# A change to a kernel

A Trainium2 kernel in raw Bass. Each change is traced through the code before it is run; then its result is given, and at the end why.

## The inputs

From the reference program:

~~~python
kernel_name = 'mk_prb_d4_jaxref_r8_d48a6e'
~~~

The reference program's inputs, by name, type and shape:

~~~text
L0_attn_x: float32 [4, 512, 128]
L0_attn_Wq: float32 [128, 128]
L0_attn_Wk: float32 [128, 128]
L0_attn_Wv: float32 [128, 128]
L0_attn_Wo: float32 [128, 128]
L0_attn_W_down_kv: float32 [128, 32]
L0_attn_W_up_k: float32 [32, 128]
L0_attn_W_up_v: float32 [32, 128]
L0_ffn_U1: float32 [128, 32]
L0_ffn_V1: float32 [32, 512]
L0_ffn_b1: float32 [512]
L0_ffn_U2: float32 [512, 32]
L0_ffn_V2: float32 [32, 128]
L0_ffn_b2: float32 [128]
L1_attn_u: float32 [128]
L1_attn_W: float32 [384, 128]
L1_attn_b: float32 [384]
L1_attn_gamma: float32 [128]
L1_attn_beta: float32 [128]
L1_ffn_w_gate: float32 [352, 128]
L1_ffn_w_up: float32 [352, 128]
L1_ffn_w_down: float32 [128, 352]
L2_attn_basis_q: float32 [32, 128]
L2_attn_phase_q: float32 [128, 32]
L2_attn_amp_q: float32 [128, 32]
L2_attn_basis_k: float32 [32, 128]
L2_attn_phase_k: float32 [128, 32]
L2_attn_amp_k: float32 [128, 32]
L2_attn_basis_v: float32 [32, 128]
L2_attn_phase_v: float32 [128, 32]
L2_attn_amp_v: float32 [128, 32]
L2_attn_basis_o: float32 [32, 128]
L2_attn_phase_o: float32 [128, 32]
L2_attn_amp_o: float32 [128, 32]
L2_ffn_router_w: float32 [128, 32]
L2_ffn_w_gate: float32 [32, 128, 96]
L2_ffn_w_up: float32 [32, 128, 96]
L2_ffn_w_down: float32 [32, 96, 128]
L2_ffn_sh_gate: float32 [128, 256]
L2_ffn_sh_up: float32 [128, 256]
L2_ffn_sh_down: float32 [256, 128]
L2_ffn_sh_gate_w: float32 [128, 1]
L3_attn_wq: float32 [128, 128]
L3_attn_bq: float32 [128]
L3_attn_wk: float32 [128, 128]
L3_attn_bk: float32 [128]
L3_attn_wv: float32 [128, 128]
L3_attn_bv: float32 [128]
L3_attn_wo: float32 [128, 128]
L3_attn_bo: float32 [128]
L3_attn_rot_cos: float32 [512, 4]
L3_attn_rot_sin: float32 [512, 4]
L3_ffn_Wg: float32 [128, 16]
L3_ffn_W1: float32 [16, 128, 256]
L3_ffn_b1: float32 [16, 256]
L3_ffn_W11: float32 [16, 128, 256]
L3_ffn_b11: float32 [16, 256]
L3_ffn_W2: float32 [16, 256, 128]
L3_ffn_b2: float32 [16, 128]
L3_ffn_Ws1: float32 [128, 512]
L3_ffn_bs1: float32 [512]
L3_ffn_Ws11: float32 [128, 512]
L3_ffn_bs11: float32 [512]
L3_ffn_Ws2: float32 [512, 128]
L3_ffn_bs2: float32 [128]
~~~

## The kernel

This version passes the check below. Parts that the changes do not touch are left out, as marked.

~~~python
import numpy as np
from contextlib import ExitStack
import concourse.bass as bass
from concourse import mybir
F32 = mybir.dt.float32
BF16 = mybir.dt.bfloat16
I32 = mybir.dt.int32
ALU = mybir.AluOpType
ACT = mybir.ActivationFunctionType
AX = mybir.AxisListType
NB, S, D = 4, 512, 128
NT = NB * S // 128
# ... lines 13 to 19 left out
        self.value, self.after = 0, {}
    def up(self, *event):
        self.value += self.by
        self.after[event] = self.value
        return self.sem, self.by
    def mark(self, *event):
        self.after[event] = self.value
# ... lines 27 to 44 left out
def build(nc, ctx, T, out):
    def sb(name, shape, dt=F32):
        return ctx.enter_context(nc.sbuf_tensor(name, shape, dt))
    signals = []
    def signal(name, by=1):
        signals.append(Signal(ctx.enter_context(nc.semaphore(name)), by))
# ... lines 51 to 53 left out
    X = sb("X", [128, NT, D])
# ... lines 55 to 57 left out
    RA = sb("RA", [128, 22528])
    RB = sb("RB", [128, 13824])
    PR = [RA[:, 12288 + 2048 * i:12288 + 2048 * i + 2048].rearrange("p (a k) -> p a k", a=4) for i in range(5)]
    identb = sb("identb", [128, 128], BF16)
    nmx = sb("nmx", [128, 3, 16])
# ... lines 63 to 91 left out
    PS = ctx.enter_context(nc.psum_tensor("PS", [128, 8, 512], F32))
    bank = [PS[:, i, :] for i in range(8)]
# ... lines 94 to 135 left out
    XMs.append(QK[:, 0, :].rearrange("p (n d) -> p n d", n=4))
# ... lines 137 to 192 left out
    PT0 = ([RB[:, 4096 + 2048 * i:4096 + 2048 * i + 2048].rearrange("p (a k) -> p a k", a=4) for i in range(4)] + PR[3:5]
# ... lines 194 to 208 left out
    FF_P, GATE_P, HID, XTURN, HTURN, DOWN = (signal("pe_" + n) for n in ("ff", "gate", "hid", "xturn", "hturn", "down"))
    LN, XT_V, CLIP, ROWMAX, MISC_V, PARTS_V, FIN, XW = (signal("dve_" + n) for n in ("ln", "xt", "clip", "rowmax", "misc", "parts", "fin", "x"))
    FF_V, GATE_V, SCAN, CARRY, ROUTE, GATED, YO_V, COMB = (signal("dve_" + n) for n in ("ff", "gate", "scan", "carry", "route", "gated", "yo", "comb"))
    SQ, XT_A, EXP, EVAC, MISC_A, FF_A, GATE_A, TANH, ROUTE_A = (signal("act_" + n) for n in ("sqrt", "xt", "exp", "evac", "misc", "ff", "gate", "tanh", "route"))
# ... lines 213 to 222 left out
    def early3():
        todo = {29: [("w3", 0)], 31: [("rope", 0)], 32: [("rope", 1)]}
        for b, n in enumerate(READY3):
            for i, name in enumerate(("stats", "scaled", "features")):
                todo.setdefault(n + i, []).append((name, b))
        n = READY3[0] + 3
        todo.setdefault(n, []).extend([("prep", 0, 0), ("prep", 0, 1)])
        for i in range(4):
            todo.setdefault(n + 1 + i // 2, []).append(("split", i))
        todo.setdefault(n + 1, []).append(("prep", 0, 3))
        return todo
    def beside(layer):
        lag = LAG
        todo = {}
        if layer == 0:
            for g in range(16):
                n = VALUES0[g, 3]
                todo.setdefault(n, []).append(("out4", g))
                todo.setdefault(n + 1, []).append(("divide", g))
                if g % 4 == 3:
                    for i, name in enumerate(("otok", "proj", "add")):
                        todo.setdefault(n + 2 + i, []).append((name, g // 4))
            for b in range(1, 4):
                for i, n in enumerate(PREP0):
                    todo.setdefault(16 * (b - 1) + n, []).append(("prep", b, i))
            return todo
        for g in range(16):
# ... lines 250 to 252 left out
            if g % 4 == 3:
                last = ("otok", "proj", "add") if layer != 2 else ("otok", "proj", "proj2", "add")
                for i, name in enumerate(last):
                    todo.setdefault(n + 2 + i, []).append((name, g // 4))
        for g in range(16):
            todo.setdefault(4 * g + 3, []).append(("max", g))
            todo.setdefault(4 * g + 4, []).append(("maxrow", g))
        for b in range(1, 4):
            for i in range(prep_steps[layer]):
                n = 16 * (b - 1) + 1 + i
                if i == prep_steps[layer] - 1:
                    n = 16 * (b - 1) + 1 + lag
                todo.setdefault(n, []).append(("prep", b, i))
        return todo
    def at(layer, k):
        return (layer, k) if k >= 0 else (layer - 1, k + 64)
    def group(layer, g):
        return (layer, g) if g >= 0 else (layer - 1, g + 16)
    early = early3()
    prep_steps = {0: 5, 2: 4, 3: 4}
    side = {layer: beside(layer) for layer in (0, 2, 3)}
    shared = ([(n, s2gu, 256, [s2d[:, c, :] for c in range(2)], None) for n in range(16)],
              [(n, w3gu[:, 16 + s_, :], 256, [w3d[:, 32 + 2 * s_ + c, :] for c in range(2)], 16 + s_) for n in range(16) for s_ in range(2)])
    topk, ntiles, nexps, ffs, dn0s, groups = (4, 2), (NT2, NT3), (32, 16), (96, 256), (6656, 9216), (2, 1)
# ... lines 277 to 290 stand in the diff
            steps += [[]] if lx or i < 22 else [[], []]
        return steps
    def spread(steps, first, rate):
        slots, credit, at = {}, 0.0, 0
        for n in range(first, STEPS):
            for i in range(4):
                credit += rate
                while credit >= 1.0:
                    credit -= 1.0
                    slots.setdefault((n, i), []).extend(steps[at] if at < len(steps) else [])
                    at += 1
        return slots, [t for s in steps[at:] for t in s]
    plan = {2: spread(expert_steps(0), 14, 2.05), 3: spread(expert_steps(1), 27, 2.25)}
    assert not plan[2][1]
    LOGITS, ROUTE_FROM, GATE_AT, EXP_AT, RANK_AT, RANK_DONE, SCATTER_FROM, LOAD_FROM = (0, 2), 3, 4, 18, 24, 26, 37, 45
    ROUTE_LATE = {2: 0, 3: 4 * (READY3[3] + 3 - LEAD)}
    def both(step, beside_step, early_step, rest):
        for n in range(LEAD + STEPS):
            now = [(layer, m) for layer, m in ((2, n), (3, n - LEAD)) if 0 <= m < STEPS]
            for i in range(4):
                for layer, m in now:
                    step(layer, m, i)
            for first in (True, False):
                for layer, m in now:
                    beside_step(layer, m, first)
            for task in early.get(n, ()):
                early_step(*task)
        for task in plan[3][1]:
            rest(1, task)
    between = {}
    def place(t, *tasks):
        between.setdefault(t, []).extend(tasks)
    for i in range(6):
        for s_ in range(10):
            place(10 * i + s_, ("w", i, s_))
# ... lines 326 to 332 left out
    place(82, ("tanh", 0))
    place(84, ("tanh", 1))
# ... lines 335 to 341 left out
    for pair in range(8):
        n, t = 2 * pair, 100 + 36 * pair
        if pair:
# ... lines 345 to 348 left out
            place(t + 4, ("tanh", n + 1))
        if pair < 7:
            for s_ in range(10):
                place(t + s_, ("x", n + 2, s_))
            place(t + 10, ("xt", n + 2))
            place(t + 15, ("xtc", n + 2), ("mm", n + 2))
            place(t + 23, ("tanh", n + 2))
            place(t + 25, ("mm", n + 3))
        for s_ in range(12):
            place(t + 10 + s_, ("h", n, s_))
            place(t + 22 + s_, ("h", n + 1, s_))
        place(t + 22, ("ht", n))
        place(t + 26, ("htc", n))
        place(t + 34, ("ht", n + 1))
    place(400, ("htc", 15))
    place(402, ("dn", 3))
# ... lines 365 to 371 stand in the diff
        def turned(bk, sources):
            for j, s in enumerate(sources):
                ins = e.transpose(bank[bk][0:s.shape[-1], j * 128:j * 128 + s.shape[0]], s, ident[0:s.shape[0], 0:s.shape[0]])
            return ins
        def mm(o, l, r, first=True, last=True):
            return e.matmul(o, l, r, start=first, stop=last)
        def to_features(layer, which=range(4)):
            pe.wait_ge(WQK0, "all")
            for i in which:
                claim(4 + i)
                pe.wait_ge(LN, "out", layer, 4 * i + 3)
                turned(4 + i, [XN[:, 4 * i + j, :] for j in range(4)]).then_inc(*XT_P.up(layer, i))
                free[4 + i] = [(XT_A if i % 2 else XT_V, layer, i)]
# ... lines 385 to 393 stand in the diff
            elif name == "prep":
                prep3(0, *more)
            elif name == "w3":
                claim(7)
                pe.wait_ge(W3A, "all")
                turned(7, [W4[:, i, :] for i in range(4)]).then_inc(*MISC.up("w3"))
                free[7] = [(MISC_V, "w3")]
        def wait_xt(layer, b):
            pe.wait_ge(XT_A if b % 2 else XT_V, layer, b)
        def prep0_first():
            wait_xt(0, 0)
            pe.wait_ge(MISC_V, "wkv")
            mm(bank[0], W4[:, 1, :], XT[:, bs(0)]).then_inc(*MISC.up("kv", 0))
            free[0] = [(MISC_A, "kv", 0)]
            mm(bank[1], W4[:, 0, :], XT[:, bs(0)]).then_inc(*MISC.up("q", 0, 0))
            free[1] = [(MISC_A, "q", 0, 0)]
# ... lines 410 to 420 left out
        def prep0(b, i):
            claim(7)
# ... lines 423 to 440 left out
        def prep2(b, i):
            claim(7)
            if i == 0:
                wait_xt(2, b)
                pe.wait_ge(MISC_A, "baT")
                mm(bank[7][0:96, :], baT2[:, 0:96], XT[:, bs(b)]).then_inc(*MISC.up("res", b))
                free[7] = [(MISC_A, "res", b)]
            elif i == 1:
                mm(bank[7], wT2[0:32, :], resT[0:32, :]).then_inc(*MISC.up("q", 2, b))
                free[7] = [(MISC_A, "q", 2, b)]
            elif i == 2:
                mm(bank[7], wT2[32:64, :], resT[32:64, :]).then_inc(*MISC.up("k", 2, b))
                free[7] = [(MISC_A, "k", 2, b)]
            else:
                for j in range(4):
                    ins = mm(bank[7][:, 128 * j:128 * j + 128], resT[64:96, 128 * j:128 * j + 128], wT2[64:96, :])
                ins.then_inc(*MISC.up("v", 2, b))
                free[7] = [(MISC_V, "v", 2, b)]
# ... lines 459 to 464 stand in the diff
                pe.wait_ge(SET, "ones")
                mm(bank[bk], wr3[:, i, :], XT[:, bs(b)], True, False)
                for h in (0, 256):
                    ins = mm(bank[bk][:, h:h + 256], br3[:, 128 * i:128 * i + 128], ones[:, :], False, h > 0)
                ins.then_inc(*MISC.up("qk"[i], 3, b))
                free[bk] = [(MISC_A, "qk"[i], 3, b)]
            elif i == 3:
                for j in range(4):
                    o = bank[bk][:, 128 * j:128 * j + 128]
                    mm(o, XT[:, 512 * b + 128 * j:512 * b + 128 * j + 128], wT3[:, 0, :], True, False)
# ... lines 475 to 480 stand in the diff
            turned(7, [fin[:, 128 * j:128 * j + 128] for j in range(4)]).then_inc(*MISC.up("x", layer, b))
            free[7] = [(XW, "x", layer, b)]
        def aside(layer, task):
            name, g, *more = task
            if name == "prep":
                (prep0, None, prep2, prep3)[layer](g, *more)
            elif name == "divide":
                claim(7)
                pe.wait_ge(MISC_A, "out4", layer, g)
                turned(7, [OT4[:, 128 * j:128 * j + 128] for j in range(4)]).then_inc(*MISC.up("out", layer, g))
                free[7] = [(MISC_V, "out", layer, g)]
            elif name == "otok":
                claim(7)
                turned(7, [Otok[:, j, :] for j in range(4)]).then_inc(*MISC.up("otok", layer, g))
                free[7] = [(MISC_A, "otf", layer, g)]
            elif name == "proj":
                claim(7)
# ... lines 498 to 508 left out
            elif name == "proj2":
                claim(7)
# ... lines 511 to 514 left out
            elif name == "maxrow":
                claim(7)
                pe.wait_ge(ROWMAX, "split", layer, g)
# ... lines 518 to 520 left out
        def value(layer, k, kt):
# ... lines 522 to 524 left out
            if kt == 0:
                claim(bk)
# ... lines 527 to 529 left out
                if layer:
                    pe.wait_ge(EXP, layer, 4 * g + 3, 3)
            if layer == 0:
                pe.wait_ge(EVAC, 0, 4 * g + 3, kt)
            for j in range(4):
                n = 4 * g + j
                ins = mm(bank[bk][32 * j:32 * j + 32, :], Vs[:, g // 4 % 2, kt, 9 * (n % 16):9 * (n % 16) + 32],
                         (PR[(n + 64 * (layer - 2)) % 5] if layer else PT0[n % 7])[:, kt, :], kt == 0, kt == 3)
# ... lines 538 to 540 left out
        def feed0():
            claim(0)
# ... lines 543 to 545 left out
            for c in range(4):
                claim(1 + c)
# ... lines 548 to 550 left out
        def feed0_out():
            claim(5)
# ... lines 553 to 555 left out
            ins.then_inc(*FF_P.up("down", 0))
            free[5] = [(FF_V, "down", 0)]
            claim(6)
            pe.wait_ge(FF_V, "down", 0)
            mm(bank[6], V2, low[:, 2, :]).then_inc(*FF_P.up("out", 0))
            free[6] = [(FF_V, "out", 0)]
        def feed0_beside(b, i):
            if i == 5:
                return
            claim(7)
# ... lines 566 to 573 left out
            elif i == 6:
# ... lines 575 to 577 left out
                ins.then_inc(*FF_P.up("down", b))
                free[7] = [(FF_A, "down", b)]
# ... lines 580 to 582 left out
        def attention0():
            for n in range(64 + 10):
                s, h, k = (n // 4) % 4, n % 4, n - TURN0
                for u in range(2):
                    if n < 64:
                        pe.wait_ge(STACK[s], 0, n // 4)
                        for qt in (2 * u, 2 * u + 1):
                            claim(qt)
# ... lines 591 to 593 left out
                    if 0 <= k < 64:
                        for kt in (2 * u, 2 * u + 1):
                            bk = 4 + kt % 2
                            claim(bk)
                            pe.wait_ge(EXP, 0, k, 3)
                            turned(bk, [Y[k % 4][:, qt, 128 * kt:128 * kt + 128] for qt in range(4)]).then_inc(*TURN.up(k, kt))
                            free[bk] = [(EVAC, 0, k, kt)]
                    if u == 0 and n in FEED0:
                        feed0_beside(*FEED0[n])
                if n == 65:
                    claim(0)
                    pe.wait_ge(W1, "all")
                    turned(0, [Wl1[:, c, :] for c in range(3)]).then_inc(*GATE_P.up("w"))
                    free[0] = [(GATE_A, "w")]
                for (g, kt), at in VALUES0.items():
                    if at == n:
                        value(0, g, kt)
                for task in side[0].get(n, ()):
                    aside(0, task)
        def logits(lx, layer, half):
            w, ncol, bk = (rw, wg3)[lx], (33, 16)[lx], 2 + half
            for b in range(4):
# ... lines 616 to 628 stand in the diff
            pe.wait_ge(SET, "oneb")
# ... lines 630 to 636 stand in the diff
            nsh, G, f, XGT = len(shared[lx]), groups[lx], ffs[lx], XGTs[lx]
            if name == "hidden":
                i = task[1]
                bk = 3 + i % 2
                claim(bk)
                if i == 0:
                    pe.wait_ge((W2S, W3S)[lx], "all")
                    if lx:
                        pe.wait_ge(B3DN, "all")
                        pe.wait_ge(B2DN, "all")
                        pe.wait_ge(BIAS_P, "sel")
                if i < nsh:
                    n, wgu, f, down, be = shared[lx][i]
                    ins = mm(bank[bk][:, 0:2 * f], XT[:, 128 * n:128 * n + 128], wgu, True, lx == 0)
                    if lx:
                        ins = mm(bank[bk][:, 0:2 * f], SELB[:, 128 * be:128 * be + 128], BI[:, :], False, True)
                else:
                    pe.wait_ge((W2, W3)[lx], "all")
                    pe.wait_ge(XG_A, lx, i)
                    for g in range(G):
                        r = G * (i - nsh) + g
                        o = bank[bk][:, 2 * f * g:2 * f * g + 2 * f]
                        if not pe.dry:
                            ins = mm(o, XGT[:, i % 2, 128 * g:128 * g + 128], RB[:, bass.ds(rows[r][0], 2 * f)], True, lx == 0)
                            if lx:
                                ins = mm(o, SELB[:, bass.ds(rows[r][2], 128)], BI[:, :], False, True)
# ... lines 663 to 666 left out
            elif name == "turned":
                i = task[1]
                claim(2)
                pe.wait_ge(ROUTE, "te", lx)
                for g in range(G):
                    r = G * (i - nsh) + g
                    if not pe.dry:
                        v = nc.values_load(TE[0:1, r:r + 1], engines=[mybir.EngineType.PE], min_val=0, max_val=nexps[lx] - 1,
                                           skip_runtime_bounds_check_because="a count of experts, cut to the last one on the chip")
                        rows[r] = (e.snap(v * (2 * f)), e.snap(v * (128 * ((f + 127) // 128)) + dn0s[lx]), e.snap(v * 128) if lx else None)
                    pe.wait_ge(XGIN[r // 2 % 3], lx, r // 2)
                    ins = e.transpose(bank[2][:, 128 * g:128 * g + 128], XG[:, r // 2 % 3, r % 2, :], ident[:, :])
                ins.then_inc(*XTURN.up(lx, i))
                free[2] = [(XG_A, lx, i)]
            elif name == "hturned":
                i = task[1]
                G, f = (1, shared[lx][i][2]) if i < nsh else (G, f)
                m = min(f, 128)
                claim(2)
                pe.wait_ge(GATED, lx, i)
                for c in range(G * (f // m)):
                    ins = e.transpose(bank[2][0:m, 128 * c:128 * c + 128], HB[:, i % 2, m * c:m * c + m], ident[:, :])
                ins.then_inc(*HTURN.up(lx, i))
# ... lines 690 to 703 stand in the diff
                        mm(o, SELB[:, 128 * be:128 * be + 128], B2, True, False)
                    elif lx and not pe.dry:
                        mm(o, SELB[:, bass.ds(rows[r][2], 128)], B2, True, False)
                    for c in range(nc_):
                        lhs = HT[0:m, i % 2, nc_ * g + c, :]
                        if i < nsh:
                            ins = mm(o, lhs, shared[lx][i][3][c], c == 0 and lx == 0, c == nc_ - 1)
                        elif pe.dry:
                            ins = e
# ... lines 713 to 719 stand in the diff
                s, h = (n // 4) % 4, n % 4
                bk = (6, 0)[i % 2]
                claim(bk)
                pe.wait_ge(STACK[s], layer, n // 4)
                mm(bank[bk], stk[0:72, s, 0, h, 128 * i:128 * i + 128], stk[0:72, s, 1, h, :]).then_inc(*SCORE.up(layer, "max", n, i))
                free[bk] = [(ROWMAX, layer, n, i)]
            if 0 <= k < 64:
                s, h = (k // 4) % 4, k % 4
                bk = (1, 5)[i % 2]
                claim(bk)
                pe.wait_ge(MAXROW[k // 4 % 2], layer, k // 4)
                mm(bank[bk], stk[0:75, s, 1, h, 128 * i:128 * i + 128], stk[0:75, s, 0, h, :]).then_inc(*SCORE.up(layer, "w", k, i))
                free[bk] = [(EXP, layer, k, i)]
            value(layer, k, i)
            if at_ in LOGITS:
                logits(lx, layer, LOGITS.index(at_))
            if at_ == RANK_AT:
                ranks(lx, layer)
            for task in plan[layer][0].get((n, i), ()):
                expert_step(lx, task)
        def beside_step(layer, n, first):
            for task in side[layer].get(n, ()):
                if first == (task[0] == "out4"):
                    aside(layer, task)
        to_features(0, (0,))
        prep0_first()
        feed0()
        to_features(0, (1, 2, 3))
# ... lines 748 to 750 left out
        def tokens1(b):
            claim(4 + b)
            pe.wait_ge(LN, "out2", 4 * b + 3)
            turned(4 + b, [XMs[b][:, j, :] for j in range(4)]).then_inc(*XT_P.up(1, b))
            free[4 + b] = [(XT_V, 1, b)]
        def gates1(b):
            for c in range(3):
                claim(c)
# ... lines 759 to 769 left out
        def feed1(task):
            name = task[0]
            if name == "wave_t":
                claim(6)
                pe.wait_ge(FF_V, "wave", 9)
                turned(6, [am[:, 0:96], am[:, 96:128], bas[0:96, 0, :], bas[0:32, 1, :]]).then_inc(*MISC.up("wT"))
                free[6] = [(MISC_A, "baT")]
            elif name == "wt":
                i = task[1]
                claim(0)
                pe.wait_ge(FF_V, "w", 5, 9)
                if i < 2:
                    turned(0, [(wg_r, wu_r)[i][:, c, :] for c in range(3)]).then_inc(*FF_P.up("wt", i))
                else:
                    turned(0, [wd_r[:, 128 * c:128 * c + (128 if c < 2 else 96)] for c in range(3)]).then_inc(*FF_P.up("wt", i))
                free[0] = [(FF_A, "wt", i)]
            elif name == "xt":
                n = task[1]
                claim(7)
                pe.wait_ge(FF_V, "x", n, 9)
                turned(7, [xq[:, n, :], xq[:, n + 1, :]]).then_inc(*FF_P.up("xt", n))
                free[7] = [(FF_A, "xt", n)]
            elif name == "mm":
                n = task[1]
                u = n % 2
                claim(u)
# ... lines 796 to 798 left out
                claim(2 + u)
                mm(bank[2 + u][:, 0:352], xqT[:, 128 * (n % 4):128 * (n % 4) + 128], wuT).then_inc(*FF_P.up("up", n))
                free[u], free[2 + u] = [(FF_V, "h", n, 0)], [(FF_V, "h", n, 1)]
            elif name == "ht":
                n = task[1]
                u = n % 2
                claim(4 + u)
                pe.wait_ge(FF_V, "h", n, 11)
                turned(4 + u, [hq[:, u, 128 * c:128 * c + (128 if c < 2 else 96)] for c in range(3)]).then_inc(*FF_P.up("ht", n))
                free[4 + u] = [(FF_A, "ht", n)]
            elif name == "dn":
                b = task[1]
                claim(6)
# ... lines 812 to 826 left out
    def dve_program(dve):
# ... lines 828 to 845 left out
        def x_last(n):
            if n in written:
                dve.wait_ge(XW, *written[n])
        def to_features(layer, which=(0, 2)):
# ... lines 850 to 880 left out
        def back_to_x(layer, b):
# ... lines 882 to 885 left out
            xv = X[:, 4 * b:4 * b + 4, :].rearrange("p n d -> p (n d)")
            e.tensor_tensor(xv, bank[7], xv, ALU.add).then_inc(*XW.up("x", layer, b))
        def aside(layer, task):
# ... lines 889 to 924 left out
            elif name == "max":
                m, k = nmx[:, (g + layer - 2) % 3, :], ms[:, g % 2, :]
                dve.wait_last(ROWMAX)
                if layer == 3 or g >= 2:
                    dve.wait_ge(MISC, "maxrow", *group(layer, g - 2))
                e.tensor_copy(k[:, 0:16], m).then_inc(*ROWMAX.up())
                dve.wait_last(ROWMAX)
                e.tensor_tensor(mr[:, :], m, k[:, 0:16], ALU.subtract).then_inc(*ROWMAX.up())
                dve.wait_last(ROWMAX)
                e.tensor_copy(k[:, 16:32], mr[:, :]).then_inc(*ROWMAX.up())
                dve.wait_last(ROWMAX)
                e.tensor_tensor(k[:, 32:48], mr[:, :], k[:, 16:32], ALU.subtract).then_inc(*ROWMAX.up("split", layer, g))
# ... lines 937 to 952 left out
        def tokens1(tiles):
            dve.wait_last(XW)
            stats1(lambda n: X[:, n, :], tiles, 1)
            yield
            dve.wait_last(FIN)
            scaled1(lambda n: X[:, n, :], lambda n: XN[:, n, :], tiles, 1, "out1")
# ... lines 959 to 985 left out
        def routing(lx, layer):
            ne, k, ncol, ntile = nexps[lx], topk[lx], (33, 16)[lx], ntiles[lx]
# ... lines 988 to 992 left out
            def up(*event):
                return ROUTE.up(*event)
# ... lines 995 to 998 left out
            if ncol > ne:
                dve.wait_last(ROUTE)
                e.tensor_copy(E[:, :, ne], L[:, :, ne]).then_inc(*up("gate"))
                yield
            dve.wait_last(ROUTE)
            e.memset(L[:, :, ne:ne + ex], NEG).then_inc(*up())
            yield
            dve.wait_last(ROUTE)
# ... lines 1007 to 1009 left out
            dve.wait_last(ROUTE)
            e.memset(M8[:, :, k:8], NEG).then_inc(*up())
            yield
            dve.wait_last(ROUTE)
# ... lines 1014 to 1016 left out
            dve.wait_last(ROUTE)
            e.tensor_tensor(M[:, :, 0:ne], L[:, :, 0:ne], M[:, :, 0:ne], ALU.not_equal).then_inc(*up())
            yield
            dve.wait_last(ROUTE)
# ... lines 1021 to 1028 left out
            for n in range(16):
                dve.wait_last(ROUTE)
# ... lines 1031 to 1035 left out
            dve.wait_ge(MISC, "count", layer)
            e.tensor_scalar(til, bank[3][:, 0:ne], 1.0 / 128.0, 0.49609375, ALU.mult, ALU.add).then_inc(*up("count", lx))
            yield
            dve.wait_last(ROUTE)
            e.tensor_scalar(til, til, MAGIC, None, ALU.add).then_inc(*up())
            yield
            dve.wait_last(ROUTE)
# ... lines 1043 to 1046 left out
            dve.wait_last(ROUTE)
            e.tensor_tensor_scan(inc, on_, til, 0.0, ALU.mult, ALU.add).then_inc(*up())
            yield
            dve.wait_last(ROUTE)
            e.tensor_tensor(bas_, inc, til, ALU.subtract).then_inc(*up())
            yield
            dve.wait_last(ROUTE)
            e.tensor_scalar(bas_, bas_, 128.0, 1.0, ALU.mult, ALU.add).then_inc(*up())
            yield
            dve.wait_last(ROUTE)
            vs = VS[:, 0:16 * ne].rearrange("p (n e) -> p n e", e=ne)
            e.tensor_tensor(vs, bank[2][:, 0:16 * ne].rearrange("p (n e) -> p n e", e=ne), bas_.unsqueeze(1).broadcast_to([128, 16, ne]), ALU.add).then_inc(*up("rank", lx))
            yield
            dve.wait_last(ROUTE)
            e.tensor_tensor(vs, vs, m3, ALU.mult).then_inc(*up())
            yield
            dve.wait_last(ROUTE)
# ... lines 1064 to 1066 left out
            dve.wait_last(ROUTE)
# ... lines 1068 to 1070 left out
            dve.wait_last(ROUTE)
# ... lines 1072 to 1077 left out
            dve.wait_last(ROUTE)
            e.tensor_reduce(EQ[0:1, 0:ntile], cm, AX.X, ALU.add).then_inc(*up())
            yield
            dve.wait_last(ROUTE)
            e.tensor_scalar(EQ[0:1, 0:ntile], EQ[0:1, 0:ntile], float(ne - 1), None, ALU.min).then_inc(*up())
            yield
            dve.wait_last(ROUTE)
# ... lines 1085 to 1090 left out
            dve.wait_last(ROUTE)
            e.tensor_reduce(sd[:, :], ev, AX.X, ALU.add).then_inc(*up())
            yield
            dve.wait_last(ROUTE)
            e.reciprocal(rs[:, :], sd[:, :]).then_inc(*up())
            yield
            dve.wait_last(ROUTE)
# ... lines 1098 to 1100 left out
            for j in range(k):
                dve.wait_last(ROUTE)
                e.tensor_tensor(eq, vs, V8[:, :, j:j + 1].broadcast_to([128, 16, ne]), ALU.is_equal).then_inc(*up())
                yield
                dve.wait_last(ROUTE)
                e.tensor_tensor(eq, eq, ev, ALU.mult).then_inc(*up())
                yield
                dve.wait_last(ROUTE)
                e.tensor_reduce(WJ[:, :, j], eq, AX.X, ALU.add).then_inc(*up())
                yield
            if ncol > ne:
                dve.wait_ge(ROUTE_A, "gate")
                e.tensor_scalar(SG[:, :], E[:, :, ne], 0.25, 0.25, ALU.mult, ALU.add).then_inc(*up())
                yield
            dve.wait_last(ROUTE)
            e.tensor_scalar(WJ[:, :, 0:k], WJ[:, :, 0:k], 0.5, None, ALU.mult).then_inc(*up("done", lx))
            yield
        def expert_step(lx, task):
            name = task[0]
            nsh, G, f = len(shared[lx]), groups[lx], ffs[lx]
            if name == "gated":
                i = task[1]
                bk = 3 + i % 2
                G, f = (1, shared[lx][i][2]) if i < nsh else (G, f)
                v = bank[bk][:, 0:2 * f * G].rearrange("p (g c k) -> p g c k", g=G, c=2)
                hb = HB[:, i % 2, 0:f * G].rearrange("p (g k) -> p g k", g=G)
                dve.wait_ge(TANH, lx, i)
# ... lines 1128 to 1136 stand in the diff
                    x_last(n)
                    dve.wait_ge(ROUTE, "done", lx)
                    e.scalar_tensor_tensor(out=X[:, n, :], in0=o[:, 0:128], scalar=0.5 if lx else SG[:, n:n + 1], in1=X[:, n, :],
                                           op0=ALU.mult, op1=ALU.add).then_inc(*XW.up("shared", lx, i))
                    written[n] = ("shared", lx, i)
                else:
                    if i - nsh >= 3:
                        dve.wait_ge(YOUT[i % 3], lx, i - 3)
                    e.tensor_copy(YOs[lx][:, i % 3, :], o[:, 0:128 * G]).then_inc(*YO_V.up(lx, i))
            elif name == "combine":
                i = task[1]
                n, j = i // topk[lx], i % topk[lx]
                dve.wait_ge(GATH[i % 6], lx, i)
                x_last(n)
                dve.wait_ge(ROUTE, "done", lx)
                e.scalar_tensor_tensor(out=X[:, n, :], in0=XG[:, i % 6 // 2, i % 2, :], scalar=WJ[:, n, j:j + 1], in1=X[:, n, :],
                                       op0=ALU.mult, op1=ALU.add).then_inc(*XW.up("routed", lx, i))
                written[n] = ("routed", lx, i)
        route = [routing(0, 2), routing(1, 3)]
        def step(layer, n, i):
            lx = layer - 2
            if n < 64:
                g, c = n // 4, 4 * (n % 4) + i
                if c == 0 and (lx or g >= 3):
                    dve.wait_ge(ROWMAX, "split", *group(layer, g - 3))
                dve.wait_ge(SCORE, layer, "max", n, i)
                e.tensor_reduce(nmx[:, (g + lx) % 3, c:c + 1], bank[(6, 0)[i % 2]], AX.X, ALU.max, negate=True).then_inc(*ROWMAX.up(layer, n, i))
            quarter[lx] = 4 * n + i - ROUTE_LATE[layer]
            if quarter[lx] >= ROUTE_FROM:
                for _ in range(3):
                    next(route[lx], None)
            for task in plan[layer][0].get((n, i), ()):
                expert_step(lx, task)
        def beside_step(layer, n, first):
            for task in side[layer].get(n, ()):
                if first == (task[0] == "out4"):
                    aside(layer, task)
        def rope(dst, src, np_, *event):
            s4 = src.rearrange("p (g j r) -> p g j r", j=4, r=2)
            d4 = dst.rearrange("p (g j r) -> p g j r", j=4, r=2)
            t4 = rtm[0:np_, 0:128].rearrange("p (g j) -> p g j", j=4)
            cb = rc[0:np_, :].unsqueeze(1).broadcast_to([np_, 32, 4])
            sb_ = rsn[0:np_, :].unsqueeze(1).broadcast_to([np_, 32, 4])
            re, im = s4[:, :, :, 0], s4[:, :, :, 1]
            dve.wait_last(MISC_V)
            e.tensor_tensor(t4, im, sb_, ALU.mult).then_inc(*MISC_V.up())
# ... lines 1183 to 1190 left out
        def early3(name, b, *more):
# ... lines 1192 to 1203 left out
            elif name == "stats":
                for n in tiles:
                    x_last(n)
                for n in tiles:
                    e.bn_stats(st[:, n, :], X[:, n, :]).then_inc(*LN.up())
# ... lines 1209 to 1213 left out
            elif name == "scaled":
# ... lines 1215 to 1218 left out
                for n in tiles:
                    scaled(n, X, XN, "out", 3, n)
# ... lines 1221 to 1228 left out
        def stats0(tiles):
            for n in tiles:
                e.bn_stats(st[:, n, :], X[:, n, :]).then_inc(*LN.up())
# ... lines 1232 to 1237 left out
        def scaled0(tiles):
# ... lines 1239 to 1242 left out
            for n in tiles:
                scaled(n, X, XN, "out", 0, n)
# ... lines 1245 to 1269 left out
        dve.wait_ge(FF_P, "down", 0)
        e.tensor_copy(low[:, 2, :], bank[5][0:32, :]).then_inc(*FF_V.up("down", 0))
# ... lines 1272 to 1305 left out
        def quant(s, ngrp, dst, src, *event):
# ... lines 1307 to 1309 left out
            if s == 0:
                ins = e.tensor_reduce(am_, s3, AX.X, ALU.max, apply_absolute_value=True)
# ... lines 1312 to 1353 left out
        def feed1(task):
# ... lines 1355 to 1368 left out
            elif name == "h":
                n, s = task[1:]
                u = n % 2
                if s == 0:
                    dve.wait_ge(FF_A, "tanh", n)
# ... lines 1374 to 1404 left out
        norm(2, X, XN, lambda: dve.wait_last(XW))
        dve.wait_last(FF_V)
        for n in range(NT):
            scaled(n, X, XN, "out", 2, n)
# ... lines 1409 to 1413 left out
        XW.mark("end")
    def act_program(act):
# ... lines 1416 to 1510 left out
        def attention0():
            for n in range(64 + 10):
                m, k = n - 1, n - TURN0
                for u in range(2):
                    if 0 <= m < 64:
                        act.wait_ge(NEGMAX, m, u)
                        for qt in (2 * u, 2 * u + 1):
                            e.activation(Y[m % 4][:, qt, :], Y[m % 4][:, qt, :], ACT.Exp, bias=nm[:, m % 4, qt:qt + 1]).then_inc(*EXP.up(0, m, qt))
                    if 0 <= k < 64:
                        if k >= 7:
                            act.wait_ge(VALUE, 0, (k - 7) // 4)
                        for kt in (2 * u, 2 * u + 1):
                            act.wait_ge(TURN, k, kt)
                            e.copy(PT0[k % 7][:, kt, :], bank[4 + kt % 2]).then_inc(*EVAC.up(0, k, kt))
                    if u == 0 and n in FEED0:
                        feed0_beside(*FEED0[n])
                if n == 64:
                    root1(1, range(0, 12))
                elif n == 65:
                    act.wait_ge(GATE_P, "w")
                    e.copy(WT1[:, :, :].rearrange("p c k -> p (c k)"), bank[0][:, 0:384]).then_inc(*GATE_A.up("w"))
                elif n == 66:
                    root1("1b", range(0, 12))
                for task in side[0].get(n, ()):
                    aside(0, task)
# ... lines 1536 to 1542 stand in the diff
                v = bank[bk][:, 0:2 * f * G].rearrange("p (g c k) -> p g c k", g=G, c=2)
                act.wait_ge(HID, lx, i)
# ... lines 1545 to 1557 stand in the diff
                c = G * (f // m)
                act.wait_ge(HTURN, lx, i)
                if i >= 2:
                    act.wait_ge(DOWN, lx, i - 2)
                e.copy(HT[0:m, i % 2, 0:c, :], bank[2][0:m, 0:128 * c].rearrange("p (c k) -> p c k", k=128)).then_inc(*HT_A.up(lx, i))
        def step(layer, n, i):
            lx, k, at_ = layer - 2, n - LAG, 4 * n + i - ROUTE_LATE[layer]
            if 0 <= k < 64:
                if i == 0 and (k >= 5 or lx):
                    last = at(layer, k - 5)
                    act.wait_ge(VALUE, last[0], last[1] // 4)
                act.wait_ge(SCORE, layer, "w", k, i)
                e.activation(PR[(k + 64 * lx) % 5][:, i, :], bank[(1, 5)[i % 2]], ACT.Exp).then_inc(*EXP.up(layer, k, i))
            if at_ == GATE_AT and lx == 0:
                act.wait_ge(ROUTE, "gate")
                e.activation(E[:, :, 32], E[:, :, 32], ACT.Tanh, scale=0.5).then_inc(*ROUTE_A.up("gate"))
            if at_ == EXP_AT:
                act.wait_ge(ROUTE, "shifted", lx)
                e.activation(E[:, :, 0:nexps[lx]], L[:, :, 0:nexps[lx]], ACT.Exp).then_inc(*ROUTE_A.up("exp", lx))
            for task in plan[layer][0].get((n, i), ()):
                expert_step(lx, task)
        def beside_step(layer, n, first):
            for task in side[layer].get(n, ()):
                if first == (task[0] == "out4"):
                    aside(layer, task)
        def early3(name, b, *more):
            if name == "stats":
                act.wait_ge(LN, "var", 3, b)
                t = slice(4 * b, 4 * b + 4)
                e.sqrt(sd[:, t], sd[:, t]).then_inc(*SQ.up(3, b))
            elif name == "features":
                if b % 2:
# ... lines 1590 to 1595 left out
        def feed0_beside(b, i):
# ... lines 1597 to 1602 left out
            elif i < 5:
                c = i - 1
                act.wait_ge(FF_P, "hid", b, c)
                act.wait_ge(FF_P, "down", b - 1)
                e.activation(Hb[:, c, :], bank[7], ACT.Identity, bias=b1c[:, c:c + 1]).then_inc(*FF_A.up("raw", b, c))
            elif i == 6:
                act.wait_ge(FF_P, "down", b)
                act.wait_ge(FF_P, "out", b - 1)
                e.copy(low[:, 2, :], bank[7][0:32, :]).then_inc(*FF_A.up("down", b))
# ... lines 1612 to 1630 left out
        EXP.mark("end0")
# ... lines 1632 to 1640 left out
        def feed1(task):
# ... lines 1642 to 1665 left out
            elif name == "tanh":
# ... lines 1667 to 1670 left out
                e.activation(hs[:, n % 2, :], bank[n % 2][:, 0:352], ACT.Tanh, scale=0.5).then_inc(*FF_A.up("tanh", n))
# ... lines 1672 to 1698 left out
    def pool_program(pool):
# ... lines 1700 to 1713 left out
        def expert_step(lx, task):
            name, k = task[0], topk[lx]
            if name == "gather":
# ... lines 1717 to 1723 left out
                if i >= 6:
                    pool.wait_ge(XW, "routed", lx, i - 6)
                e.indirect_dma_start(XG[:, i % 6 // 2, i % 2, :], None, yd[lx],
                                     bass.IndirectOffsetOnAxis(ap=IDX[:, n, j:j + 1], axis=0)).then_inc(*GATH[i % 6].up(lx, i))
        def scatter(lx, i):
            if i == 0:
                pool.wait_ge(ROUTE, "index", lx)
# ... lines 1731 to 1763 left out
        def beside_step(layer, n, first):
            if first:
# ... lines 1766 to 1778 left out
        for n in range(64):
            for u in range(2):
                if n >= 4:
                    pool.wait_ge(EXP, 0, n - 4, 2 * u + 1)
# ... lines 1783 to 1791 left out
        pool.wait_ge(EXP, "end0")
# ... lines 1793 to 1799 left out
    def sp_program(sp):
        e = sp.e
        def split_out(layer, b, which=range(16)):
# ... lines 1803 to 1857 left out
        def beside_step(layer, n, first):
            if first:
# ... lines 1860 to 1864 left out
        def weights(lx, i):
            if i < 0:
                return
            if i == 0:
                sp.wait_ge(ROUTE, "done", lx)
# ... lines 1870 to 1916 left out
            sp.wait_ge(BIAS_P, "all")
            e.dma_start(d_b2.rearrange("c e k -> e c k"), BPu).then_inc(*B2UP.up("all"))
            sp.wait_ge(B3UP, "all")
            e.dma_start(BI, d_b3.rearrange("c e k -> (c e) k")).then_inc(*B3DN.up("all"))
            sp.wait_ge(B2UP, "all")
            e.dma_start(B2, d_b2.rearrange("c e k -> (c e) k")).then_inc(*B2DN.up("all"))
        def expert_step(lx, task):
            name = task[0]
            nsh, G = len(shared[lx]), groups[lx]
            if name == "rows":
                r = task[1]
                u = r // 2 % 3
                sp.wait_ge(SCAT, lx, "all")
                if r >= 6:
                    sp.wait_ge(XTURN, lx, nsh + (r - 5) // G)
                elif lx:
# ... lines 1933 to 1939 stand in the diff
                e.dma_start(yd[lx][128 * r:128 * r + 128 * G, :].rearrange("(t p) d -> p t d", p=128),
                            YOs[lx][:, i % 3, :].rearrange("p (t d) -> p t d", d=128)).then_inc(*YOUT[i % 3].up(lx, i))
                YOUT[i % 3].mark(lx, "all")
        xin = T["L0_attn_x"].rearrange("b s d -> (b s) d").rearrange("(n p) d -> p n d", p=128)
        e.dma_start(X[:, 0:4, :], xin[:, 0:4, :]).then_inc(*X0_IN.up("all"))
        e.dma_start(ident[:, :], T["k_ident"]).then_inc(*WQK0.up())
        for i, n in ((1, "Wk"), (2, "Wv"), (0, "Wq")):
            e.dma_start(W4[:, i, :], T["L0_attn_" + n]).then_inc(*WQK0.up("all"))
        e.dma_start(X[:, 4:16, :], xin[:, 4:16, :]).then_inc(*X_IN.up("all"))
        e.dma_start(wdn, T["L0_attn_W_down_kv"]).then_inc(*WLAT0.up())
        e.dma_start(Wuk, T["L0_attn_W_up_k"]).then_inc(*WLAT0.up())
        e.dma_start(Wuv, T["L0_attn_W_up_v"]).then_inc(*WLAT0.up("all"))
        e.dma_start(U1, T["L0_ffn_U1"]).then_inc(*W0.up())
        e.dma_start(V1, T["L0_ffn_V1"]).then_inc(*W0.up())
        e.dma_start(U2, T["L0_ffn_U2"].rearrange("(c p) r -> p c r", p=128)).then_inc(*W0.up())
        e.dma_start(V2, T["L0_ffn_V2"]).then_inc(*W0.up())
# ... lines 1956 to 1995 left out
        sp.wait_ge(XW, "x", 1, 3)
# ... lines 1997 to 1999 left out
        sp.wait_ge(XW, "end")
        e.dma_start(out.rearrange("b s d -> (b s) d").rearrange("(n p) d -> p n d", p=128), X[:, :, :]).then_inc(*STORE.up("all"))
# ... lines 2002 to 2008 left out
    def _(e):
        pe_program(Engine(e))
    @block.vector
    def _(e):
        dve_program(Engine(e))
    @block.scalar
    def _(e):
        act_program(Engine(e))
    @block.gpsimd
    def _(e):
        pool_program(Engine(e))
    @block.sync
    def _(e):
# ... lines 2022 to 2057 left out
~~~

## The check

Each version is built for the chip and then run in the instruction-level simulator with its race detector on. The run must end, and the outputs must be finite and agree with the reference within bounds. A version can fail by a data race, a semaphore race, a deadlock, NaN or inf, wrong values, a read of memory that it has not written, or a refusal by the build. The simulator fills memory that was never written with NaN and refuses most reads of bytes that still belong to an earlier tile.

## Change 1, to the kernel above

~~~diff
--- before.py
+++ after.py
@@ -277,14 +277,16 @@
     items = [len(shared[lx]) + ntiles[lx] // groups[lx] for lx in range(2)]
     def expert_steps(lx):
         nsh, G, ni = len(shared[lx]), groups[lx], items[lx]
-        steps = [[("hidden", 0)], [("gated", 0)]]
+        def some(name, i, first=0):
+            return [(name, i)] if first <= i < ni else []
+        steps = [[("hidden", 0)], [("tanh", 0)], [("hidden", 1), ("gated", 0)], [("tanh", 1)]]
         for i in range(ni):
-            r = G * (i - nsh + 4)
-            steps.append(([("rows", r)] if r >= 0 and r % 2 == 0 and r < ntiles[lx] else []) + [("hturned", i)])
-            steps.append([("hidden", i + 1)] if i + 1 < ni else [])
-            steps.append(([("gated", i + 1)] if i + 1 < ni else []) + ([("turned", i + 2)] if nsh <= i + 2 < ni else []))
-            steps.append([("down", i)])
-        steps += [[] for _ in range(10)]
+            r = G * (i - nsh + 5)
+            steps.append(([("rows", r)] if r >= 0 and r % 2 == 0 and r < ntiles[lx] else []) + some("hturned", i) + some("out", i - 1))
+            steps.append(some("hidden", i + 2) + some("htaken", i) + some("gated", i + 1))
+            steps.append(some("turned", i + 3, nsh) + some("tanh", i + 2))
+            steps.append(some("down", i) + some("taken", i + 3, nsh))
+        steps += [[("out", ni - 1)]] + [[] for _ in range(9)]
         pairs = 16 * topk[lx]
         for i in range(pairs + 6):
             steps.append(([("combine", i - 6)] if i >= 6 else []) + ([("gather", i)] if i < pairs else []))
@@ -365,7 +367,8 @@
     place(408, ("dnc", 3))
     def pe_program(pe):
         e = pe.e
-        free = [[] for _ in range(8)]
+        free = [[] for _ in range(9)]
+        down_bank = bank[2][:, 256:512]
         def claim(bk):
             for what, *event in free[bk]:
                 pe.wait_ge(what, *event)
@@ -385,9 +388,13 @@
         def features3(b):
             bk = FEATURES3[b]
             claim(bk)
+            if bk == 2:
+                claim(8)
             pe.wait_ge(LN, "out", 3, 4 * b + 3)
             turned(bk, [XN[:, 4 * b + j, :] for j in range(4)]).then_inc(*XT_P.up(3, b))
             free[bk] = [(XT_A if b % 2 else XT_V, 3, b)]
+            if bk == 2:
+                free[8] = free[2]
         def early3(name, b, *more):
             if name == "features":
                 features3(b)
@@ -459,6 +466,8 @@
         def prep3(b, i):
             bk = 7 if b else (3, 4, 7, 2)[i]
             claim(bk)
+            if bk == 2:
+                claim(8)
             if i < 2:
                 wait_xt(3, b)
                 pe.wait_ge(MISC_V, "rope")
@@ -475,6 +484,8 @@
                     ins = mm(o, ones[:, 0:128], brow[:, 256:384], False, True)
                 ins.then_inc(*MISC.up("v", 3, b))
                 free[bk] = [(MISC_V, "v", 3, b), (MISC_A, "v", 3, b)]
+                if bk == 2:
+                    free[8] = free[2]
         def back_to_x(layer, b):
             claim(7)
             pe.wait_ge(FIN, layer, b) if layer < 2 else pe.wait_ge(MISC_A, "fin", layer, b)
@@ -616,13 +627,18 @@
                 wait_xt(layer, b)
             pe.wait_ge((W2A, W3A)[lx], "all")
             claim(bk)
+            if bk == 2:
+                claim(8)
             for n in range(8):
                 ins = mm(bank[bk][:, 33 * n:33 * n + ncol], XT[:, 1024 * half + 128 * n:1024 * half + 128 * n + 128], w)
             ins.then_inc(*MISC.up("logits", layer, half))
             free[bk] = [(ROUTE, "logits", lx, half)]
+            if bk == 2:
+                free[8] = free[2]
         def ranks(lx, layer):
             ne = nexps[lx]
             claim(2)
+            claim(8)
             claim(3)
             pe.wait_ge(ROUTE, "counts", lx)
             pe.wait_ge(SET, "trib")
@@ -630,7 +646,7 @@
             mm(bank[2][:, 0:16 * ne], trib[:, :], MB[:, 0:16 * ne], True, False)
             mm(bank[2][:, 0:16 * ne], oneb[:, :], MC[:, 0:16 * ne], False, True).then_inc(*MISC.up("rank", layer))
             mm(bank[3][:, 0:ne], oneb[:, :], MC[:, 16 * ne:17 * ne]).then_inc(*MISC.up("count", layer))
-            free[2], free[3] = [(ROUTE, "rank", lx)], [(ROUTE, "count", lx)]
+            free[2], free[8], free[3] = [(ROUTE, "rank", lx)], [(ROUTE, "rank", lx)], [(ROUTE, "count", lx)]
         rows = {}
         def expert_step(lx, task):
             name = task[0]
@@ -690,14 +706,13 @@
                 free[2] = [(HT_A, lx, i)]
             elif name == "down":
                 i = task[1]
-                bk = 3 + i % 2
                 G, f = (1, shared[lx][i][2]) if i < nsh else (G, f)
                 m = min(f, 128)
                 nc_ = f // m
-                claim(bk)
+                claim(8)
                 pe.wait_ge(HT_A, lx, i)
                 for g in range(G):
-                    o = bank[bk][:, 128 * g:128 * g + 128]
+                    o = down_bank[:, 128 * g:128 * g + 128]
                     r = G * (i - nsh) + g
                     if lx and i < nsh:
                         be = shared[lx][i][4]
@@ -713,7 +728,7 @@
                         else:
                             ins = mm(o, lhs, RB[0:m, bass.ds(rows[r][1] + 128 * c, 128)], c == 0 and lx == 0, c == nc_ - 1)
                 ins.then_inc(*DOWN.up(lx, i))
-                free[bk] = [(XW, "shared", lx, i)] if i < nsh else [(YO_V, lx, i)]
+                free[8] = [(XW, "shared", lx, i)] if i < nsh else [(YO_V, lx, i)]
         def step(layer, n, i):
             lx, k, at_ = layer - 2, n - LAG, 4 * n + i - ROUTE_LATE[layer]
             if n < 64:
@@ -1128,9 +1143,9 @@
                 e.scalar_tensor_tensor(out=hb, in0=hb, scalar=1.0, in1=v[:, :, 0, :], op0=ALU.add, op1=ALU.mult).then_inc(*GATED.up())
                 dve.wait_last(GATED)
                 e.tensor_tensor(hb, hb, v[:, :, 1, :], ALU.mult).then_inc(*GATED.up(lx, i))
-            elif name == "down":
+            elif name == "out":
                 i = task[1]
-                o = bank[3 + i % 2]
+                o = bank[2][:, 256:512]
                 dve.wait_ge(DOWN, lx, i)
                 if i < nsh:
                     n = shared[lx][i][0]
@@ -1536,7 +1551,7 @@
         def expert_step(lx, task):
             name = task[0]
             nsh, G, f = len(shared[lx]), groups[lx], ffs[lx]
-            if name == "hidden":
+            if name == "tanh":
                 i = task[1]
                 bk = 3 + i % 2
                 G, f = (1, shared[lx][i][2]) if i < nsh else (G, f)
@@ -1545,13 +1560,13 @@
                 if i >= 2:
                     act.wait_ge(HTURN, lx, i - 2)
                 e.activation(HB[:, i % 2, 0:f * G].rearrange("p (g k) -> p g k", g=G), v[:, :, 0, :], ACT.Tanh, scale=0.5).then_inc(*TANH.up(lx, i))
-            elif name == "turned":
+            elif name == "taken":
                 i = task[1]
                 act.wait_ge(XTURN, lx, i)
                 if i - nsh >= 2:
                     act.wait_ge(HID, lx, i - 2)
                 e.copy(XGTs[lx][:, i % 2, :], bank[2][:, 0:128 * G]).then_inc(*XG_A.up(lx, i))
-            elif name == "hturned":
+            elif name == "htaken":
                 i = task[1]
                 G, f = (1, shared[lx][i][2]) if i < nsh else (G, f)
                 m = min(f, 128)
@@ -1933,7 +1948,7 @@
                     sp.wait_ge(XW, "routed", 0, 16 * topk[0] - 1)
                 e.dma_start(XG[:, u, :, :], xd[lx][128 * r:128 * r + 256, :].rearrange("(t p) d -> p t d", p=128)).then_inc(*XGIN[u].up(lx, r // 2))
                 XGIN[u].mark(lx, "all")
-            elif name == "down" and task[1] >= nsh:
+            elif name == "out" and task[1] >= nsh:
                 i = task[1]
                 r = G * (i - nsh)
                 sp.wait_ge(YO_V, lx, i)
~~~

### Trace

1. The diff, in order.
 - `expert_steps`: two more lead-in steps. `rows` uses offset 5; `hidden` runs two items ahead, `turned` three. New names are `tanh`, `htaken`, `taken`, `out`.
 - `free` gets entry 8, for `down_bank = bank[2][:, 256:512]`.
 - `features3`, `prep3`, `logits`, `ranks`: on bank 2, also claim and refill entry 8.
 - PE `down`: moves from bank `3 + i % 2` to bank 2, columns 256:512, under claim(8).
 - DVE `down` becomes `out` and reads that half.
 - ACT `hidden`/`turned`/`hturned` become `tanh`/`taken`/`htaken`.
 - SP's store moves from `down` to `out`.

2. Do the halves of bank 2 overlap in bytes? `turned` writes 128*G columns: 256 for lx 0, 128 for lx 1. `hturned` writes G*(f//m) blocks of 128: shared f=256 gives 2, routed lx 0 gives 2*(96//96)=2, lx 1 gives 256//128=2. All end at column 256. `down` writes 256 + 128*G at most, so 512. Byte ranges are disjoint.

3. Can a transpose damage a down sum through the written bits? PE emits all matmuls of one `down` consecutively, and each 128-column group opens with start and finishes before the next. No transpose falls inside a group, so clearing the bank's bits afterwards harms only finished sums, whose data stays.

4. Item schedule, middle trip i=20, lx 0 (nsh=16). Slot 0: rows r=2*(20-16+5)=18, hturned 20, out 19. Slot 1: hidden 22, htaken 20, gated 21. Slot 2: turned 23, tanh 22. Slot 3: down 20, taken 23. Lead-in: hidden 0; tanh 0; hidden 1 with gated 0; tanh 1. Round 0 then has hturned 0 after gated 0, and hidden 2 after gated 0. The last `out` follows the loop.

5. Are the double buffers still closed? HB[i%2]: tanh 22 overwrites item 20 after `act.wait_ge(HTURN, lx, i - 2)`, issued in slot 0. HT: htaken 20 waits DOWN 18. XGT: taken 23 waits HID 21, issued one round earlier. YOs[i%3]: `out` waits YOUT of i-3. Each wait names an event emitted earlier.

6. XG slots: for r=18, u=9%3=0, last held by r=12, item 22. SP waits XTURN at nsh+(18-5)//2=22, and turned 22 ran in round 19. First load r=0 comes at i=11; turned 16 comes at i=13. For lx 1, r=i-32+5, the wait names item 32+r-5=i, already turned. The first even r is 0 at i=27, before turned 32 at i=29. Closed.

7. Could hidden now outrun the read of bank 3 or 4? Its new release line after `hidden` is among lines 663-666, left out. PE's own later `hturned` waits GATED(i), and hturned 20 precedes hidden 22 on PE. Since TANH precedes GATED, both readers of hidden 20 are done. This closes without the missing lines.

8. Do the later combines miss fixed `READY3` points? Combine indices move by 2. If NT2 is 96, ni is 64; block 0's last combine moves from index 310 to 312. At rate 2.05 from n=14, it moves from (51,3) to (52,0). Blocks 1, 2, 3 move from (57,2), (63,2), (69,1) to (57,3), (63,3), (69,2). Block 0's moves from n=51 to n=52, the others stay in their n, and early tasks follow the four quarters. NT2 and READY3 are left out; the printed lines show no miss.

9. A possible cycle: can a bank claim at a layer change wait for a reader only issued later? Layer 2 has logits at quarters 0 and 2 and ranks at 24, before experts at quarter 56. Layer 3's features need X after layer 2's combines, which follow the last `out`. No cycle appears. Register lifetimes grow, as `rows[r]` now spans four items; the Trainium skill does not say what the limit is.

10. Now the engines that touch bank 2. Disjoint bytes are not the whole rule: "PSUM — Partial Sum Buffer" states that two different engines on one bank and 32-partition quadrant at once raise a collision even at disjoint columns, so guards must be by bank. In slot 3 of round 20, ACT `taken` 23 runs `e.copy(XGTs[lx][:, i % 2, :], bank[2][:, 0:128 * G])`. PE has issued `turned` 23 and goes straight to `down` 20, waiting `claim(8)` and `pe.wait_ge(HT_A, lx, i)`. Entry 8 holds `(YO_V, lx, 19)`, a DVE event; HT_A 20 is raised by htaken 20, which ACT runs before taken 23. Neither is XG_A 23. Does anything else on PE wait for it? `free[2] = [(XG_A, lx, i)]` is met only by claim(2), in hturned 21, after `down` 20. So a PE write of bank 2 and an ACT read of bank 2 are unordered across all quadrants.

11. A second pair. In slot 0 of round 21, DVE `out` 20 reads `bank[2][:, 256:512]` after DOWN 20. PE `hturned` 21 claims entry 2 (XG_A 23) and waits GATED 21, which DVE raised before `out` 20. Nothing makes PE wait for YO_V 20 before transposing into columns 0:256. The same occurs with shared items, where entry 8 holds XW. Before the change, down sums lay in banks 3 and 4 under one claim per bank, so this exposure is new.

12. Forecast: buffers, item order and slot reuse close. What remains is bank 2, shared by PE, ACT and DVE under two independent claims; the missing ordering in steps 10 and 11 holds on every item. It should appear as a PSUM bank conflict, counted as a data race. The doubt is whether the detector compares banks or only bytes, since the bytes are disjoint.

Verdict before the run: it fails with a data race (chance of passing: 42 in 100).

### Result

The version failed with a data race.

~~~text
PsumBankConflict: PSUM bank conflict (core 0): DVE READ(PS) and the earlier PE WRITE(PS) both use PSUM bank 2, partitions 0-31, and nothing orders them: the earlier instruction is PE instruction #2087 and engine DVE is only synchronized with PE instructions through #2084.
Prior Instruction I-2940 :  PE Matmult out=[dt.float32@PS_set+1152:[[4096, 128], [1, 128]]] in=[dt.float32@ident_set:[[128, 128], [1, 128]], dt.float32@RA_set+9856:[[22528, 128], [1, 128]]] start_tensor_calc=True stop_tensor_calc=True is_transpose=True tile_size=(128, 128) tile_position=(0, 0)  update:S[pe_hturn]++1
Current Instruction I-15560 : DVE TensorScalarPtr wait:S[dve_route]>=106 out=[dt.float32@X_set:[[2048, 128], [1, 128]]] in=[dt.float32@PS_set+1280:[[4096, 128], [1, 128]], dt.float32@RA_set+8416:[[22528, 128], [1, 1]], dt.float32@X_set:[[2048, 128], [1, 128]]] op0=AluOpType.mult reverse0=False op1=AluOpType.add reverse1=False apply_transpose=False is_tensor_scalar_addr=False is_scalar_tensor_tensor=True is_tensor_tensor_scan=False negate_second_output=False  update:S[dve_x]++1
~~~

## Trying a fix

Step 11 found this fault. I-2940 (#2087) is PE's `hturned` transpose at PS+1152, bank 2 column 128; DVE `out` reads PS+1280, column 256, synchronized only through #2084. `down_bank` set it off. Down needs a bank whose readers share one claim, covering step 10 too: `3 + (i + 1) % 2`.

~~~diff
--- before.py
+++ after.py
@@ -369,5 +369,4 @@
         e = pe.e
         free = [[] for _ in range(9)]
-        down_bank = bank[2][:, 256:512]
         def claim(bk):
             for what, *event in free[bk]:
@@ -710,8 +709,9 @@
                 m = min(f, 128)
                 nc_ = f // m
-                claim(8)
+                bk = 3 + (i + 1) % 2
+                claim(bk)
                 pe.wait_ge(HT_A, lx, i)
                 for g in range(G):
-                    o = down_bank[:, 128 * g:128 * g + 128]
+                    o = bank[bk][:, 128 * g:128 * g + 128]
                     r = G * (i - nsh) + g
                     if lx and i < nsh:
@@ -729,5 +729,5 @@
                             ins = mm(o, lhs, RB[0:m, bass.ds(rows[r][1] + 128 * c, 128)], c == 0 and lx == 0, c == nc_ - 1)
                 ins.then_inc(*DOWN.up(lx, i))
-                free[8] = [(XW, "shared", lx, i)] if i < nsh else [(YO_V, lx, i)]
+                free[bk] = [(XW, "shared", lx, i)] if i < nsh else [(YO_V, lx, i)]
         def step(layer, n, i):
             lx, k, at_ = layer - 2, n - LAG, 4 * n + i - ROUTE_LATE[layer]
@@ -1146,5 +1146,5 @@
             elif name == "out":
                 i = task[1]
-                o = bank[2][:, 256:512]
+                o = bank[3 + (i + 1) % 2]
                 dve.wait_ge(DOWN, lx, i)
                 if i < nsh:
~~~

Item i+1's hidden output is gated in slot 1, before `down` i claims that bank in slot 3. `out` i reads it in the next slot 0, before `hidden` i+3 claims it in slot 1, so no wait cycle appears. Bank 2 keeps only transposes read by ACT under claim(2). Entry 8 merely repeats old waits. The risk is that the release in lines 663-666, likely GATED, differs, or that a left-out wait assumed the old item distances. Chance of passing: 80 in 100.

The patched version passed the check.

The pass confirms that the bank 2 conflict is gone; the patched version was not run on a chip. Down sums again share a claim list with hidden outputs. Given up is their separate place: `down` i waits for the reader of `hidden` i+1, and `hidden` i+3 for `out` i. The release in lines 663-666 was a guess at left-out lines; the pass agrees with it. Entry 8 stays as a redundant copy. The sentence of the try that bank 2 keeps only transposes read by ACT holds for the expert tasks alone: the first half of `logits`, `ranks` and `prep3(0, 3)` also write bank 2 with matmuls that DVE reads, and they too go through `claim(2)`.

## Why change 1 failed

The rule that decides the case is that engines are kept apart in PSUM by bank and 32-partition quadrant, not by bytes; the message and the Trainium skill's page "PSUM — Partial Sum Buffer" both give it. Before the change, one claim list per bank covered down sums and hidden outputs. On a chip an overlap in time raises a collision even at disjoint columns and can corrupt the read, by that page.

The trace in hindsight. The forecast was right. Step 11 decided it: it names this pair, `out` against the next `hturned`, and says that shared items have it too.

Step 2 is false in "All end at column 256": `turned` for lx 1 writes 128*1 columns and ends at 128.

Step 12 is false in "holds on every item": the step 10 pair needs `turned` i+3, which exists only for nsh <= i+3 < ni, so from `down` 13 for lx 0, and the step 11 pair needs a next item.

Step 8 rests on an assumed NT2 of 96 and an unprinted READY3. The result settles step 12's doubt: the detector compares banks. Step 10's ACT pair was not reported; the patched version has neither pair, since its down sums leave bank 2.

To carry over. When a change splits one PSUM bank into halves with separate release lists, check that each engine's access to one half is ordered against the other engines' accesses to the other half, since the guard is by bank and quadrant and disjoint columns do not help.
